# A change to a kernel

A Trainium2 kernel in raw Bass. Each change is traced through the code before it is run; then its result is given, and at the end why.

## The inputs

The reference program's inputs, by name, type and shape:

~~~text
x: float32 [8, 128, 128]
ctx_768: float32 [8, 77, 96]
L0_xattn_q_w: float32 [128, 128]
L0_xattn_q_b: float32 [128]
L0_xattn_kv_w: float32 [96, 256]
L0_xattn_kv_b: float32 [256]
L0_xattn_proj_w: float32 [128, 128]
L0_xattn_proj_b: float32 [128]
L0_ffn_norm_scale: float32 [128]
L0_ffn_wg: float32 [128, 16]
L0_ffn_bg: float32 [16]
L0_ffn_w1: float32 [16, 128, 256]
L0_ffn_b1: float32 [16, 256]
L0_ffn_w2: float32 [16, 128, 128]
L0_ffn_b2: float32 [16, 128]
L1_xattn_Wq: float32 [128, 1024]
L1_xattn_Wk: float32 [96, 1024]
L1_xattn_Wv: float32 [96, 1024]
L1_xattn_Wo: float32 [1024, 128]
L1_xattn_bo: float32 [128]
L1_ffn_Wr: float32 [128, 8]
L1_ffn_br: float32 [8]
L1_ffn_W1: float32 [8, 128, 512]
L1_ffn_b1: float32 [8, 512]
L1_ffn_W2: float32 [8, 512, 128]
L1_ffn_b2: float32 [8, 128]
~~~

## The kernel

This version passes the check below. Parts that the changes do not touch are left out, as marked.

~~~python
from contextlib import ExitStack
import numpy as np
import concourse.bass as bass
from concourse import mybir
ALU = mybir.AluOpType
ACT = mybir.ActivationFunctionType
F32 = mybir.dt.float32
I32 = mybir.dt.int32
U32 = mybir.dt.uint32
AX_X = mybir.AxisListType.X
B = 8
T = 128
D = 128
M = 77
# ... lines 15 to 41 left out
C_ONE = C_LT + 128
C_IOTA = C_ONE + 128
C_HEAD = C_IOTA + 48
# ... lines 45 to 48 left out
C_ALL = C_NH + 1
def shape_constants():
# ... lines 51 to 55 left out
    c[:, C_IOTA:C_IOTA + 48] = np.arange(48)
# ... lines 57 to 204 left out
def build(nc, x, ctxT, cst, q_w, q_b, kv_w, kv_b, proj_w, proj_b, norm_s, wg, bg, wp0, b2_0,
# ... lines 206 to 210 left out
    with ExitStack() as ctx:
        def sb(name, shape, dt=F32):
            return ctx.enter_context(nc.sbuf_tensor(name, shape, dt))
        def sem(name):
            return ctx.enter_context(nc.semaphore(name))
        bank = {n: ctx.enter_context(nc.psum_tensor(f"bank_{n}", [128, 512], F32))
                for n in ("S0", "S1", "S2", "S3", "T0", "T1", "O", "M")}
        filled = {n: sem(f"filled_{n}") for n in bank}
        freed = {n: sem(f"freed_{n}") for n in bank}
        C = sb("C", [128, C_ALL])
        ident = C[:, C_ID:C_ID + 128]
        before = C[:, C_LT:C_LT + 128]
        ones = C[:, C_ONE:C_ONE + 128]
# ... lines 224 to 243 left out
        Wv_sb = sb("Wv_sb", [DC, 1024])
        Wo_sb = sb("Wo_sb", [128, 8, 128])
        bo_sb = sb("bo_sb", [128, 128])
        Wr_sb = sb("Wr_sb", [128, 8])
        br_sb = sb("br_sb", [128, 8])
        b21_sb = sb("b21_sb", [8, 128])
        wr_l, br_l, b2_l = (wg_sb, Wr_sb), (bg_sb, br_sb), (b20_sb, b21_sb)
        keys1 = sb("keys1", [128, 8 * 2 * B * M])
        K1 = keys1[:].rearrange("p (c k m) -> p c k m", c=8, k=2)
        a0, a1, a2 = GH * B * M, GH * B * M + B * T, GH * B * M + B * T + B * NH * (HD[0] + 1)
        assert a2 <= 4 * 2 * B * M
        KX0 = keys1[:, 0:a0].rearrange("p (j c) -> p j c", j=GH)
        QT0 = keys1[:, a0:a1]
        V0 = keys1[0:M, a1:a2].rearrange("p (b h d) -> p b h d", b=B, h=NH)
        shared = sb("shared", [128, max([B * NH * (HD[1] + 1), NH * B * M] + [DEPTH[n] * WCOL[n] for n in range(2)])])
        V1 = shared[0:M, 0:B * NH * (HD[1] + 1)].rearrange("p (b h d) -> p b h d", b=B, h=NH)
        KF0 = shared[:, 0:NH * B * M].rearrange("p (h c) -> p h c", h=NH)
        w0 = shared[:, 0:DEPTH[0] * WCOL[0]].rearrange("p (u c) -> p u c", c=WCOL[0])
        w1 = shared[:, 0:DEPTH[1] * WCOL[1]].rearrange("p (u c) -> p u c", c=WCOL[1])
        XT1 = sb("XT1", [128, 128])
        QT1 = sb("QT1", [128, 2, 8, 128])
        XT0 = QT1[:, 0, :, :].rearrange("p c t -> p (c t)")
        scratch = sb("scratch", [128, 2 * NG * GM])
        P = scratch[:].rearrange("p (s g c) -> p s g c", s=2, g=NG)
        PT = sb("PT", [M, NG, GH * 128])
        negmax = sb("negmax", [128, NG, GH])
        recip = sb("recip", [128, NG, NH])
        OS = sb("OS", [128, 2, NH * 64])
        OT = sb("OT", [128, 8, 128])
        XNT = sb("XNT", [128, 128])
        zeros = sb("zeros", [128, 128])
        warm = sb("warm", [128, 512], mybir.dt.bfloat16)
        st6 = sb("st6", [128, B, 6])
        mv = sb("mv", [128, B, 2])
        var_eps = sb("var_eps", [128, B])
        rstd = sb("rstd", [128, B])
        rms = sb("rms", [128, B])
        rrms = sb("rrms", [128, B])
        lg = sb("lg", [128, 16])
        top8 = sb("top8", [128, 8])
        idx8 = sb("idx8", [128, 8], U32)
        vdif = sb("vdif", [128, B, 8])
        vexp = sb("vexp", [128, B, 8])
        vsum = sb("vsum", [128, B])
        vrec = sb("vrec", [128, B])
        gates = sb("gates", [128, B, 4])
        hot = sb("hot", [128, B, 4, 16])
        mask = sb("mask", [128, B, 16])
        mcum = sb("mcum", [128, B, 16])
        posm = sb("posm", [128, 16])
        prod = sb("prod", [128, 4, 16])
        slot_f = sb("slot_f", [128, B, 4])
        slot_u = sb("slot_u", [128, B, 4], U32)
        gfp = sb("gfp", [128, B, 4, 16])
        gf = sb("gf", [128, B, 16])
        mexp = sb("mexp", [128, 64])
        act_c = sb("act_c", [128, 1])
        act_bc = sb("act_bc", [128, 128])
        pos_c = sb("pos_c", [128, 1])
        ohj = sb("ohj", [128, 48])
        table = sb("table", [1, 96], I32)
        region_shift = sb("region_shift", [128, 16])
        red = sb("red", [128, B, 4])
        yslot = sb("yslot", [128, B, 4], U32)
        gfT = sb("gfT", [16, B * 128])
        G = sb("G", [128, 2, 4, 128])
        xin = sb("xin", [128, 8, 128])
        xeT = sb("xeT", [128, 8, 128])
        ha, hb, th, hu = (scratch[:, 512 * n:512 * n + 512].rearrange("p (u t) -> p u t", u=4) for n in range(4))
        hs = sb("hs", [128, 8, 128])
        h1 = (ha, hb)
        yo = sb("yo", [128, 8, 128])
        ld_x = [sem(f"ld_x{n}") for n in range(2)]
        ld_a = sem("ld_a")
        ld_b = sem("ld_b")
        ld_c = sem("ld_c")
        dve_step = sem("dve_step")
        pool_step = sem("pool_step")
        ones_v = sem("ones_v")
        zero_set = sem("zero_set")
        warm_ready = sem("warm_ready")
        keys_zeroed = sem("keys_zeroed")
        keys1_zeroed = sem("keys1_zeroed")
        keys_spread = [sem(f"keys_spread{n}") for n in range(2)]
        zeroed = [sem(f"zeroed{n}") for n in range(REGION + 1)]
        xb_ready = sem("xb_ready")
        ln_stats = sem("ln_stats")
        ln_rstd = sem("ln_rstd")
        xa_ready = sem("xa_ready")
        exp_done = sem("exp_done")
        rt_stats = sem("rt_stats")
        rt_rstd = sem("rt_rstd")
        xn_ready = sem("xn_ready")
        vdif_ready = sem("vdif_ready")
        vexp_ready = sem("vexp_ready")
        mask_ready = sem("mask_ready")
        slot_ready = sem("slot_ready")
        scattered = [sem(f"scattered{n}") for n in range(2)]
        gf_ready = sem("gf_ready")
        mexp_ready = sem("mexp_ready")
        act_ready = sem("act_ready")
        ohj_ready = sem("ohj_ready")
        yslot_ready = sem("yslot_ready")
        base_ready = sem("base_ready")
        gathered = [sem(f"gathered{n}") for n in range(2)]
        gathered_1 = [sem(f"gathered_1_{b}") for b in range(B)]
        combined = sem("combined")
        x_in = [[sem(f"x_in{n}_{q}") for q in range(RING)] for n in range(2)]
        w_in = [[sem(f"w_in{n}_{q}") for q in range(DEPTH[n])] for n in range(2)]
        bias_up = sem("bias_up")
        th_ready = sem("th_ready")
        hs_ready = sem("hs_ready")
        y_out = [[sem(f"y_out{n}_{half}") for half in range(2)] for n in range(2)]
        ha_ready = sem("ha_ready")
        hu_ready = sem("hu_ready")
        out_done = sem("out_done")
        def J(b, *what):
            return job[(b, *what)]
        def product(what, layer, b, n=0):
            bk = bank_of(what, layer, b, n)
            return bk, J(bk, what, layer, b, n)
        def pvjob(layer, b, g):
            return product("pv", layer, b, g if layer else 0)
        def tbank(q):
            return f"T{q % 2}"
        def hbank(q):
            return f"S{q % 4}"
        def ybank(q):
            return ("O", "M")[q % 2]
        def unit_use(bk, layer, i, d, q):
            per = DEPTH[layer] // LOOP_SHARE[bk]
            return i * per + (J(bk, "loop", layer) + per * d + q // LOOP_SHARE[bk] + 1)
        def unit_count(layer, i, d, q, ring=1):
            return i * (DEPTH[layer] // ring) + (DEPTH[layer] * d + q) // ring + 1
        def expert_loop(engine, step, layer, deepest):
            for p in range(DEPTH[layer]):
                step(0, p, True, False)
            with engine.Fori(1, TURNS[layer]) as i:
                for p in range(DEPTH[layer]):
                    step(i, p, False, False)
            for p in range(deepest):
                step(TURNS[layer], p, False, True)
        def at(layer, p, lag, first, last):
            d, q = (p - lag) // DEPTH[layer], (p - lag) % DEPTH[layer]
            if first and d < 0 or last and d >= 0:
                return None
            return d, q
        def load_tokens(engine, layer, i, p, first):
            unit = UNIT[layer]
            row = engine.value_load(table[0:1, bass.ds(i * DEPTH[layer] + p, 1)], min_val=0, max_val=REGION * E[layer])
            row = engine.snap(row * 128)
            before_it = at(layer, p, RING, first, False)
            if before_it:
                engine.wait_ge(filled[tbank(p)], unit_use(tbank(p), layer, i, *before_it))
            r = p % RING
            engine.dma_start(xin[:, unit * r:unit * r + unit, :],
                             xs_dram[bass.ds(row, 128 * unit), :].rearrange("(u p) d -> p u d", p=128))\
                .then_inc(x_in[layer][r], 16)
        def load_weights(engine, layer, i, d, q, first):
            wp, wbuf = ((wp0, w0), (wp1, w1))[layer]
            ex = engine.value_load(table[0:1, bass.ds(i * DEPTH[layer] + (DEPTH[layer] * d + q + UNITS[layer]), 1)],
                                   min_val=0, max_val=E[layer] - 1)
            if not first:
                engine.wait_ge(filled[ybank(q)], unit_use(ybank(q), layer, i, d - 1, q))
            engine.dma_start(wbuf[:, q, :], wp[bass.ds(ex, 1), :, :].rearrange("e p n -> p (e n)"))\
                .then_inc(w_in[layer][q], 16)
        block = ctx.enter_context(nc.Block())
        @block.sync
        def _(sp):
# ... lines 413 to 424 left out
            for n in range(2):
                sp.wait_ge(freed[f"T{n}"], J(f"T{n}", "k0", n))
                cols = slice(4 * M * n, 4 * M * (n + 1))
# ... lines 428 to 430 left out
            sp.wait_ge(zero_set, 1)
            xz = xs_dram[0:REGION * E[0] * 128, :].rearrange("(e r p) d -> r p e d", r=REGION, p=128)
            for r in range(REGION):
                sp.dma_start(xz[r], zeros[:, None, :].to_broadcast([128, E[0], D])).then_inc(zeroed[r], 16)
            sp.dma_start(xs_dram[REGION * E[0] * 128:rows, :].rearrange("(u p) d -> p u d", p=128),
                         zeros[:, None, :].to_broadcast([128, 2, D])).then_inc(zeroed[REGION], 16)
            sp.dma_start(Wk_sb[:], Wk).then_inc(ld_c, 16)
            sp.dma_start(Wv_sb[:], Wv).then_inc(ld_c, 16)
            sp.dma_start(Wq_sb[:], Wq).then_inc(ld_c, 16)
            sp.dma_start(Wo_sb[:], Wo).then_inc(ld_c, 16)
            sp.dma_start(bo_sb[:], bo.partition_broadcast(128)).then_inc(ld_c, 16)
            sp.dma_start(Wr_sb[:], Wr).then_inc(ld_c, 16)
            sp.dma_start(br_sb[:], br.partition_broadcast(128)).then_inc(ld_c, 16)
            sp.dma_start(b21_sb[:], b2_1).then_inc(ld_c, 16)
            for layer in range(2):
                sp.wait_ge(freed["O"], J("O", "table", layer))
                def step(i, p, first, last):
                    if first and p == 0:
                        for q in range(EARLY[layer]):
                            load_weights(sp, layer, i, 0, q, first)
                        sp.wait_ge(scattered[layer], 16 * B * TOPK[layer])
                        sp.wait_ge(zeroed[REGION], 16)
                    if p % RING == 0:
                        load_tokens(sp, layer, i, p, first)
                    if not (first and p < EARLY[layer]):
                        load_weights(sp, layer, i, 0, p, first)
                expert_loop(sp, step, layer, 0)
            for n in range(2):
                for half in range(2):
                    sp.wait_ge(y_out[n][half], 16 * STORES[n])
            sp.wait_ge(out_done, 16 * B)
        @block.gpsimd
        def _(pool):
            steps = [0]
            def link(ins):
                steps[0] += 1
                ins.then_inc(pool_step, 1)
                pool.wait_ge(pool_step, steps[0])
            nc.gpsimd.memset(zeros[:], 0.0).then_inc(zero_set, 1)
            nc.gpsimd.memset(V0[:], 1.0).then_inc(ones_v, 1)
            nc.gpsimd.memset(KF0[:, 0:8, :], 0.0).then_inc(keys_zeroed, 1)
            def rsqrt_eps(dst, tmp, src, n):
                link(nc.gpsimd.tensor_scalar(tmp, src, EPS, None, ALU.add))
                return nc.gpsimd.tensor_tensor(dst, tmp, C[:, C_NH:C_NH + 1].to_broadcast([128, n]) if n > 1 else C[:, C_NH:C_NH + 1], ALU.pow)
            pool.wait_ge(ld_a, LD_A)
            pool.wait_ge(ln_stats, 1)
            rsqrt_eps(rstd[:], var_eps[:], mv[:, :, 1], B).then_inc(ln_rstd, 1)
            pool.wait_ge(ld_b, LD_B)
            for b in range(B):
                nc.gpsimd.tensor_tensor(XB[:, b, :], X[:, b, :], pb_sb[:], ALU.add).then_inc(xb_ready, 1)
            nc.gpsimd.memset(K1[:, 4:8, :, :], 0.0).then_inc(keys1_zeroed, 1)
            def route_rstd(layer, b):
                pool.wait_ge(rt_stats, layer * B + b + 1)
                if layer == 0:
                    link(rsqrt_eps(rstd[:, b:b + 1], var_eps[:, b:b + 1], mv[:, b, 1:2], 1))
                    link(nc.gpsimd.tensor_scalar(rms[:, b:b + 1], mv[:, b, 1:2], rstd[:, b:b + 1], rstd[:, b:b + 1],
                                                 ALU.mult, ALU.mult))
                    rsqrt_eps(rrms[:, b:b + 1], var_eps[:, b:b + 1], rms[:, b:b + 1], 1).then_inc(rt_rstd, 1)
                else:
                    rsqrt_eps(rstd[:, b:b + 1], var_eps[:, b:b + 1], mv[:, b, 1:2], 1).then_inc(rt_rstd, 1)
            def scatter(layer, b):
                pool.wait_ge(slot_ready, layer * B + b + 1)
                if layer == 0:
                    pool.wait_ge(zeroed[b], 16)
                for k in range(TOPK[layer]):
                    nc.gpsimd.indirect_dma_start(
                        out=xs_dram, out_offset=bass.IndirectOffsetOnAxis(ap=slot_u[:, b, k:k + 1], axis=0),
                        in_=XN[:, b, :], in_offset=None).then_inc(scattered[layer], 16)
            def gather(layer, b):
                if b >= 2 and layer == 0:
                    pool.wait_ge(combined, b - 1)
                for k in range(TOPK[layer]):
                    nc.gpsimd.indirect_dma_start(
                        out=G[:, b % 2, k, :] if layer == 0 else G[:, b // 4, b % 4, :],
                        out_offset=None, in_=ys_dram[layer],
                        in_offset=bass.IndirectOffsetOnAxis(ap=yslot[:, b, k:k + 1], axis=0))\
                        .then_inc(gathered[b % 2] if layer == 0 else gathered_1[b], 16)
            def ln_pow(b):
                pool.wait_ge(ln_stats, b + 2)
                rsqrt_eps(rstd[:, b:b + 1], var_eps[:, b:b + 1], mv[:, b, 1:2], 1).then_inc(ln_rstd, 1)
# ... lines 511 to 516 stand in the diff
                def step(i, p, first, last):
                    where = at(layer, p, 2, first, last)
                    if layer == 0 and where:
                        d, q = where
                        pool.wait_ge(w_in[0][q], 16 * i + 16 * (d + 1))
                        nc.gpsimd.tensor_tensor(w0[:, q, 385:386], w0[:, q, 385:386], ones[:, 0:1], ALU.add)\
                            .then_inc(bias_up, 1)
                    if not last and p % RING > 0:
                        load_tokens(pool, layer, i, p, first)
                return step
            pool.wait_ge(freed["O"], J("O", "table", 0))
            pool.wait_ge(scattered[0], 16 * B * TOPK[0])
            pool.wait_ge(zeroed[REGION], 16)
            expert_loop(pool, expert_steps(0), 0, 2)
            pool.wait_ge(yslot_ready, 1)
            for half in range(2):
                pool.wait_ge(y_out[0][half], 16 * STORES[0])
            nc.gpsimd.memset(V1[:, :, :, HD[1]:HD[1] + 1], 1.0).then_inc(ones_v, 1)
            gather(0, 0)
            gather(0, 1)
            ln_pow(0)
            gather(0, 2)
            ln_pow(1)
            for b in range(B - 1):
                if b + 3 < B:
                    gather(0, b + 3)
                if b + 2 < B:
                    ln_pow(b + 2)
                if 0 <= b - 1:
                    route_rstd(1, b - 1)
                if 0 <= b - 2:
                    scatter(1, b - 2)
            route_rstd(1, B - 2)
            route_rstd(1, B - 1)
            for b in range(B - 3, B):
                scatter(1, b)
            pool.wait_ge(freed["O"], J("O", "table", 1))
            pool.wait_ge(scattered[1], 16 * B * TOPK[1])
            expert_loop(pool, expert_steps(1), 1, 0)
            pool.wait_ge(yslot_ready, 2)
            for half in range(2):
                pool.wait_ge(y_out[1][half], 16 * STORES[1])
            pool.wait_ge(combined, B)
            for b in range(B):
                gather(1, b)
        @block.scalar
        def _(act):
            act.dma_start(C[:], cst).then_inc(ld_a, 16)
            act.dma_start(ctx_sb[:], ctxT).then_inc(ld_a, 16)
            act.dma_start(kvw_sb[:], kv_w).then_inc(ld_a, 16)
            act.dma_start(kvb_sb[:], kv_b).then_inc(ld_a, 16)
            def copy_out(bk, n, dst, src, func=ACT.Copy, **kw):
                act.wait_ge(filled[bk], n)
                nc.scalar.activation(dst, src, func, **kw).then_inc(freed[bk], 1)
            act.wait_ge(ld_a, LD_A)
            act.wait_ge(ones_v, 1)
            for n in range(2):
                bk = ("O", "M")[n]
                copy_out(bk, J(bk, "v0", n), V0[:, 4 * n:4 * n + 4, :, 0:8],
                         bank[bk][0:M, :].rearrange("p (b h d) -> p b h d", b=4, h=NH))
            copy_out("S0", J("S0", "xT0", 0), XT0[:, 0:512], bank["S0"][:])
            copy_out("T0", J("T0", "q0", 0), QT0[:, 0:512], bank["T0"][:], ACT.Identity, bias=qb_sb[:, 0:1])
            def exps(layer, b, g):
                act.wait_ge(freed[f"S{g}"], J(f"S{g}", "scores", layer, b, g))
                pg = P[:, b % 2, g, :]
                nc.scalar.activation(pg, pg, ACT.Exp, scale=float(HD[layer]) ** -0.5).then_inc(exp_done, 1)
            def pT_out(layer, b, g):
                if b > 0:
                    bk, n = pvjob(layer, b - 1, g)
                    act.wait_ge(filled[bk], n)
                elif layer:
                    bk, n = pvjob(0, B - 1, g)
                    act.wait_ge(filled[bk], n)
                bk = f"T{g % 2}"
                copy_out(bk, J(bk, "pT", layer, b, g), PT[:, g, :], bank[bk][0:M, :])
            def xT_out(b):
                if b > 0:
                    act.wait_ge(filled["M"], J("M", "q", b - 1, 1))
                copy_out("M", J("M", "xT", b), XT1[:], bank["M"][:, 0:128])
            def q_out(b, n):
                if b >= 2:
                    act.wait_ge(filled["S3"], J("S3", "scores", 1, b - 2, 3))
# ... lines 599 to 622 left out
            def k1_out(start, count):
                if start == 0:
                    act.wait_ge(keys1_zeroed, 1)
                for n in range(start, start + count):
                    bk = f"S{n % 4}"
                    c, half = n // 2, n % 2
                    act.wait_ge(filled[bk], J(bk, "k1", n))
                    for k in range(2):
                        r = slice(64 * k, 64 * k + 64)
                        ins = nc.scalar.activation(K1[r, c, k, 308 * half:308 * half + 308], bank[bk][r, 0:308],
                                                   ACT.Copy)
                    ins.then_inc(freed[bk], 1)
            def attention_0():
                for g in range(NG):
                    exps(0, 0, g)
                for b in range(B + 2):
                    now, following, last, routed = b < B, b + 1 < B, 0 <= b - 1 < B, 0 <= b - 2 < B
                    if now:
                        pT_out(0, b, 0)
                    if b == B + 1:
                        k1_out(5, 3)
                    if routed:
                        xnT_out(0, b - 2)
                    if not now:
                        k1_out(0 if b == B else 8, 1)
                    if now:
                        pT_out(0, b, 1)
                    if following:
                        exps(0, b + 1, 0)
                    if last:
                        oT_out(0, b - 1, 0)
                    if b == B:
                        k1_out(1, 1)
                    if now:
                        pT_out(0, b, 2)
                    if following:
                        exps(0, b + 1, 1)
                    if routed:
                        gate_exps(0, b - 2)
                    if not now:
                        k1_out(2 if b == B else 9, 3 if b == B else 2)
                    if now:
                        pT_out(0, b, 3)
                    if following:
                        exps(0, b + 1, 2)
                        exps(0, b + 1, 3)
            def attention_1():
                for g in range(NG):
                    exps(1, 0, g)
                for b in range(B - 1):
                    last, routed = 0 <= b - 1, 0 <= b - 2
                    pT_out(1, b, 0)
                    xT_out(b + 1)
                    pT_out(1, b, 1)
                    if last:
                        oT_out(1, b - 1, 0)
                    q_out(b + 1, 0)
                    q_out(b + 1, 1)
                    pT_out(1, b, 2)
                    if last:
                        oT_out(1, b - 1, 1)
                    exps(1, b + 1, 0)
                    pT_out(1, b, 3)
                    exps(1, b + 1, 1)
                    if routed:
                        xnT_out(1, b - 2)
                        gate_exps(1, b - 2)
                    exps(1, b + 1, 2)
                    exps(1, b + 1, 3)
                pT_out(1, B - 1, 0)
                pT_out(1, B - 1, 1)
                oT_out(1, B - 2, 0)
                oT_out(1, B - 2, 1)
                pT_out(1, B - 1, 2)
                pT_out(1, B - 1, 3)
                xnT_out(1, B - 3)
                oT_out(1, B - 1, 0)
                oT_out(1, B - 1, 1)
                gate_exps(1, B - 3)
                xnT_out(1, B - 2)
                xnT_out(1, B - 1)
                gate_exps(1, B - 2)
                gate_exps(1, B - 1)
            def gT_out(layer):
                for n in range(2):
                    bk = f"T{n}"
# ... lines 709 to 720 stand in the diff
                def step(i, p, first, last):
                    if not last:
                        before_it = at(layer, p, RING, first, False)
                        if before_it:
                            hbk = hbank(before_it[1])
                            act.wait_ge(filled[hbk], unit_use(hbk, layer, i, *before_it))
                        tb = tbank(p)
                        act.wait_ge(filled[tb], unit_use(tb, layer, i, 0, p))
                        x0 = unit * (p % RING)
                        nc.scalar.activation(xeT[:, x0:x0 + unit, :],
                                             bank[tb][:, 0:w].rearrange("p (u t) -> p u t", u=unit), ACT.Copy)\
                            .then_inc(freed[tb], 1)
                    where = at(layer, p, LAG_H[layer], first, last)
                    if layer == 0 and where:
                        d, q = where
                        s2 = slice(2 * (q % 2), 2 * (q % 2) + 2)
                        act.wait_ge(ha_ready, unit_count(0, i, d, q))
                        nc.scalar.activation(th[:, s2, :], ha[:, s2, :], ACT.Tanh, scale=ALPHA / 2)\
                            .then_inc(th_ready, 1)
                    where = at(layer, p, LAG_Y[layer], first, last)
                    if where:
                        d, q = where
                        yb, r = ybank(q), q % RING
                        half = r // 2
                        if layer == 0 and q % 2 == 0 and (not first or q >= RING):
                            act.wait_ge(y_out[0][half], 16 * unit_count(0, i, d, q, RING) - 16)
                        act.wait_ge(filled[yb], unit_use(yb, layer, i, d, q))
                        nc.scalar.activation(yo[:, unit * r:unit * r + unit, :],
                                             bank[yb][:, 0:w].rearrange("p (u t) -> p u t", u=unit),
                                             ACT.Copy, scale=(0.5, 1.0)[layer]).then_inc(freed[yb], 1)
                        if q % 2 == 1:
                            for written in (q - 1, q):
                                act.wait_ge(freed[ybank(written)], unit_use(ybank(written), layer, i, d, written))
                            act.dma_start(
                                ys_dram[layer][bass.ds(i * (DEPTH[layer] * w) + (DEPTH[layer] * d + q - 1) * w, 2 * w), :]
                                .rearrange("(u p) d -> p u d", p=128),
                                yo[:, 2 * half * unit:2 * (half + 1) * unit, :]).then_inc(y_out[layer][half], 16)
                            if layer == 1 and not (last and q + 1 >= DEPTH[layer]) and not (first and q + 1 < RING):
                                act.wait_ge(y_out[layer][1 - half], 16 * unit_count(layer, i, d, q + 1, RING) - 16)
                return step
            expert_loop(act, expert_steps(0), 0, LAG_Y[0])
            gT_out(0)
            for n in range(16):
                bk = f"S{n % 4}"
                b, half = n // 2, n % 2
                copy_out(bk, J(bk, "v1", n), V1[:, b, 8 * half:8 * half + 8, 0:64],
                         bank[bk][0:M, :].rearrange("p (h d) -> p h d", h=8))
            xT_out(0)
            q_out(0, 0)
            q_out(0, 1)
            attention_1()
            expert_loop(act, expert_steps(1), 1, LAG_Y[1])
            gT_out(1)
            for b in range(B):
                act.wait_ge(combined, B + b + 1)
                act.dma_start(out[b], X[:, b, :]).then_inc(out_done, 16)
        @block.vector
        def _(dve):
            steps = [0]
            def link(ins):
                steps[0] += 1
                ins.then_inc(dve_step, 1)
                dve.wait_ge(dve_step, steps[0])
            def stats(src, b):
                link(nc.vector.bn_stats(st6[:, b, :], src))
                return nc.vector.bn_aggr(mv[:, b, :], st6[:, b, :])
            nc.vector.memset(warm[:], 0.0).then_inc(warm_ready, 1)
            nc.vector.memset(KF0[:, 8:16, :], 0.0).then_inc(keys_zeroed, 1)
            for b in range(B):
                dve.wait_ge(ld_x[b // 4], 16)
                ins = stats(X[:, b, :], b)
            ins.then_inc(ln_stats, 1)
            def keys_out(n):
                bk = f"T{n}"
                dve.wait_ge(filled[bk], J(bk, "k0", n))
                for j in range(GH):
                    ins = nc.vector.tensor_scalar(KX0[:, j, 308 * n:308 * n + 308], bank[bk][:, 0:308],
                                                  kvb_sb[:, 0:1], C[:, C_HEAD + j:C_HEAD + j + 1], ALU.add, ALU.mult)
                ins.then_inc(freed[bk], 1)
            dve.wait_ge(ld_a, LD_A)
# ... lines 801 to 808 left out
            def shift(layer, b, g):
# ... lines 810 to 818 left out
                nc.vector.tensor_tensor(P[:, b % 2, g, :].rearrange("p (h m) -> p h m", h=GH), sc,
                                        negmax[:, g, :, None].to_broadcast([128, GH, M]), ALU.add)\
                    .then_inc(freed[bk], 1)
            def pv_out(layer, b, g):
                bk, n = pvjob(layer, b, g)
# ... lines 824 to 835 left out
                nc.vector.tensor_tensor(dst, o[:, :, 0:d], recip[:, g, 0:heads, None].to_broadcast([128, heads, d]),
# ... lines 837 to 847 left out
            def normed(layer, b):
                dve.wait_ge(rt_rstd, layer * B + b + 1)
# ... lines 850 to 857 left out
            def choose(layer, b):
# ... lines 859 to 869 left out
                link(nc.vector.tensor_tensor(hot[:, b, 0:k, 0:e],
                                             C[:, None, C_IOTA:C_IOTA + e].to_broadcast([128, k, e]),
                                             idx8[:, 0:k, None].to_broadcast([128, k, e]), ALU.is_equal))
# ... lines 873 to 882 left out
            def place(layer, b):
# ... lines 884 to 886 left out
                nc.vector.tensor_tensor(posm[:, 0:e], bank[bk][:, 0:e], C[:, C_RB:C_RB + e], ALU.add)\
                    .then_inc(freed[bk], 1)
                dve.wait_ge(freed[bk], n)
                link(nc.vector.tensor_tensor(prod[:, 0:k, 0:e], hot[:, b, 0:k, 0:e],
                                             posm[:, None, 0:e].to_broadcast([128, k, e]), ALU.mult))
# ... lines 892 to 981 left out
            def tables(layer):
# ... lines 983 to 987 left out
                nc.vector.tensor_copy(mexp[:].rearrange("p (e t) -> p e t", t=cand),
                                      mcum[:, B - 1, 0:e, None].to_broadcast([128, e, cand]))\
# ... lines 990 to 992 left out
                if k > 1:
                    link(nc.vector.tensor_tensor(gates[:, :, 0:k], vexp[:, :, 0:k],
                                                 vrec[:, :, None].to_broadcast([128, B, k]), ALU.mult))
# ... lines 996 to 998 left out
                nc.vector.tensor_tensor(act_c[0:nc_, :], bank["O"][0:nc_, 0:1], C[0:nc_, o:o + 1], ALU.is_gt)\
                    .then_inc(freed["O"], 1)
                dve.wait_ge(freed["O"], J("O", "count", layer))
                nc.vector.tensor_scalar(act_bc[0:nc_, :], C[0:nc_, C_ONE:C_ONE + 128], act_c[0:nc_, :], None, ALU.mult)\
# ... lines 1003 to 1006 left out
                nc.vector.tensor_scalar(ohj[0:nc_, 0:nt], C[0:nc_, C_IOTA:C_IOTA + nt], pos_c[0:nc_, :],
# ... lines 1008 to 1014 left out
                nc.vector.tensor_tensor(region_shift[:, 0:e], bank["M"][:, 0:e], C[:, C_RB:C_RB + e], ALU.subtract)\
                    .then_inc(freed["M"], 1)
                dve.wait_ge(freed["M"], J("M", "start", layer))
                for b in range(B):
                    ins = nc.vector.tensor_tensor(gfp[:, b, 0:k, 0:e], hot[:, b, 0:k, 0:e],
                                                  region_shift[:, None, 0:e].to_broadcast([128, k, e]), ALU.mult)
# ... lines 1021 to 1026 left out
                for b in range(B):
                    ins = nc.vector.tensor_tensor(gfp[:, b, 0:k, 0:e], hot[:, b, 0:k, 0:e],
                                                  gates[:, b, 0:k, None].to_broadcast([128, k, e]), ALU.mult)
# ... lines 1030 to 1045 left out
            def expert_steps(layer):
                def step(i, p, first, last):
# ... lines 1048 to 1058 left out
                    if scaled:
                        d, q = scaled
                        number = unit_count(0, i, d, q)
                        m2, r = slice(2 * (q % 2), 2 * (q % 2) + 2), q % RING
                        dve.wait_ge(th_ready, number)
                        nc.vector.scalar_tensor_tensor(hu[:, m2, :], th[:, m2, :], 1.0, ha[:, m2, :],
                                                       ALU.add, ALU.mult).then_inc(hu_ready, 1)
                    if hidden:
                        dh, qh = hidden
                        hbk = hbank(qh)
                        s2 = slice(2 * (qh % 2), 2 * (qh % 2) + 2)
                        h = bank[hbk][:, :].rearrange("p (half u t) -> p half u t", half=2, u=2)
                        dve.wait_ge(filled[hbk], unit_use(hbk, 0, i, dh, qh))
                        nc.vector.tensor_scalar(ha[:, s2, :], h[:, 0, :, :], w0[:, qh, 384:385], LIMIT,
                                                ALU.add, ALU.min).then_inc(ha_ready, 1)
                    if scaled:
                        dve.wait_ge(hu_ready, number)
                        nc.vector.scalar_tensor_tensor(hs[:, 2 * r:2 * r + 2, :], hb[:, m2, :], 1.0 - LIMIT,
                                                       hu[:, m2, :], ALU.max, ALU.mult).then_inc(hs_ready, 1)
                    if hidden:
                        dve.wait_ge(bias_up, unit_count(0, i, dh, qh))
                        if not first or p > LAG_HS:
                            dve.wait_ge(hs_ready, unit_count(0, i, dh, qh) - 2)
                        nc.vector.tensor_scalar(hb[:, s2, :], h[:, 1, :, :], w0[:, qh, 385:386], LIMIT + 1.0,
                                                ALU.add, ALU.min).then_inc(freed[hbk], 1)
                return step
            expert_loop(dve, expert_steps(0), 0, LAG_HS)
            base(0)
            dve.wait_ge(ld_c, LD_C)
            combine(0, 0)
            combine(0, 1)
            attn_norm(0)
            attn_norm(1)
            attention_1()
            tables(1)
            expert_loop(dve, expert_steps(1), 1, LAG_H[1])
            base(1)
            for b in range(B):
                combine(1, b)
        @block.tensor
        def _(pe):
            def use(bk, n):
                if n > 1:
                    pe.wait_ge(freed[bk], n - 1)
                return bank[bk]
            def keep_clock(o, n=1):
                for _ in range(n):
                    nc.tensor.matmul(o[:], warm[:, 0:128], warm[:], start=True, stop=True)
            pe.wait_ge(warm_ready, 1)
            keep_clock(bank["T0"], WARM[0])
            pe.wait_ge(ld_a, LD_A)
            for n in range(2):
                bk = f"T{n}"
                o = use(bk, J(bk, "k0", n))
                nc.tensor.matmul(o[:, 0:308], kvw_sb[:, 0:128], ctx_sb[:, 308 * n:308 * n + 308],
                                 start=True, stop=True).then_inc(filled[bk], 1)
            for n in range(2):
                bk = ("O", "M")[n]
                o = use(bk, J(bk, "v0", n))
                for c in range(4):
                    b = 4 * n + c
                    ins = nc.tensor.matmul(o[0:M, 128 * c:128 * c + 128], ctx_sb[:, M * b:M * b + M],
                                           kvw_sb[:, 128:256], start=True, stop=True)
                ins.then_inc(filled[bk], 1)
            for n in range(2):
                bk = f"S{n}"
                o = use(bk, J(bk, "xT0", n))
                keep_clock(o, WARM[1])
                for c in range(4):
                    pe.wait_ge(xa_ready, 4 * n + c + 1)
                    ins = nc.tensor.transpose(o[:, 128 * c:128 * c + 128], XA[:, 4 * n + c, :], ident)
                ins.then_inc(filled[bk], 1)
            def q0(n):
                bk = f"T{n}"
                o = use(bk, J(bk, "q0", n))
                keep_clock(o, WARM[2])
                pe.wait_ge(freed[f"S{n}"], J(f"S{n}", "xT0", n))
                nc.tensor.matmul(o[:], qw_sb[:], XT0[:, 512 * n:512 * n + 512], start=True, stop=True)\
                    .then_inc(filled[bk], 1)
            q0(0)
            def scores(layer, b, groups=range(NG)):
                if layer == 0 and b % 4 == 0 and groups[0] == 0:
                    pe.wait_ge(freed[f"T{b // 4}"], J(f"T{b // 4}", "q0", b // 4))
                    pe.wait_ge(keys_spread[b // 4], 16 * NG)
# ... lines 1143 to 1149 stand in the diff
                    o = use(f"S{g}", J(f"S{g}", "scores", layer, b, g))
                    if layer == 0:
                        ins = nc.tensor.matmul(o[:, 0:GM], QT0[:, T * b:T * b + T],
                                               KF0[:, GH * g:GH * g + GH, M * b:M * b + M], start=True, stop=True)
                    else:
                        for c in (2 * g, 2 * g + 1):
                            ins = nc.tensor.matmul(o[:, 2 * M * (c % 2):2 * M * (c % 2 + 1)], QT1[:, b % 2, c, :],
                                                   K1[:, c, :, M * b:M * b + M], start=True, stop=True)
                    ins.then_inc(filled[f"S{g}"], 1)
            def probsT(layer, b, g):
                bk = f"T{g % 2}"
                o = use(bk, J(bk, "pT", layer, b, g))
                pe.wait_ge(exp_done, NG * (B * layer + b) + g + 1)
                for j in range(GH):
                    ins = nc.tensor.transpose(o[0:M, 128 * j:128 * j + 128], P[:, b % 2, g, M * j:M * j + M], ident)
                ins.then_inc(filled[bk], 1)
            def pv(layer, b, g):
                bk, n = pvjob(layer, b, g)
                if layer or g == 0:
                    use(bk, n)
                if layer == 0 and b == 0 and g == 0:
                    for m in range(2):
                        pe.wait_ge(freed[("O", "M")[m]], J(("O", "M")[m], "v0", m))
                if layer == 1 and b == 0 and g == 0:
                    pe.wait_ge(ones_v, 2)
                    for m in range(4):
                        pe.wait_ge(freed[f"S{m}"], J(f"S{m}", "v1", 12 + m))
                tb = f"T{g % 2}"
                pe.wait_ge(freed[tb], J(tb, "pT", layer, b, g))
                d = HD[layer] + 1
                for j in range(GH):
                    h = GH * g + j
                    c = j if layer else h
                    v = (V0, V1)[layer]
                    ins = nc.tensor.matmul(bank[bk][:, d * c:d * c + d], PT[:, g, 128 * j:128 * j + 128],
                                           v[:, b, h, :], start=True, stop=True)
                if layer or g == NG - 1:
                    ins.then_inc(filled[bk], 1)
            def outT(layer, b, n):
                bk, number = product("oT", layer, b, n)
                o = use(bk, number)
                for g in (range(2 * n, 2 * n + 2) if layer else (0,)):
                    pk, done = pvjob(layer, b, g)
                    pe.wait_ge(freed[pk], done)
                if layer:
                    for c in range(4):
                        cc = 4 * n + c
                        ins = nc.tensor.transpose(o[:, 128 * c:128 * c + 128], OS[:, b % 2, 128 * cc:128 * cc + 128],
                                                  ident)
                else:
                    ins = nc.tensor.transpose(o[:, 0:128], OS[:, b % 2, 0:128], ident)
                ins.then_inc(filled[bk], 1)
            def proj(layer, b):
                bk, number = product("proj", layer, b)
                o = use(bk, number)
                for n in range(1 + layer):
                    tk, done = product("oT", layer, b, n)
                    pe.wait_ge(freed[tk], done)
                if layer == 0:
                    if b == 0:
                        pe.wait_ge(ld_b, LD_B)
                    ins = nc.tensor.matmul(o[:, 0:128], OT[:, 0, :], pw_sb[:], start=True, stop=True)
                else:
                    for c in range(8):
                        ins = nc.tensor.matmul(o[:, 0:128], OT[:, c, :], Wo_sb[:, c, :], start=(c == 0), stop=(c == 7))
                ins.then_inc(filled[bk], 1)
            def xnT(layer, b):
                bk, number = product("xnT", layer, b)
                o = use(bk, number)
                pe.wait_ge(xn_ready, layer * B + b + 1)
                nc.tensor.transpose(o[:, 0:128], XN[:, b, :], ident).then_inc(filled[bk], 1)
            def logits(layer, b):
                bk, number = product("logits", layer, b)
                o = use(bk, number)
                tk, done = product("xnT", layer, b)
                pe.wait_ge(freed[tk], done)
                nc.tensor.matmul(o[:, 0:E[layer]], XNT[:], wr_l[layer][:], start=True, stop=True)\
                    .then_inc(filled[bk], 1)
            def rank(layer, b):
                bk, number = product("rank", layer, b)
# ... lines 1230 to 1239 left out
                nc.tensor.transpose(o[:, 0:128], XA[:, b, :], ident).then_inc(filled["M"], 1)
# ... lines 1241 to 1357 left out
            def tables(layer):
# ... lines 1359 to 1370 left out
                nc.tensor.matmul(ps[0:n, 0:1], C[0:n, C_LT:C_LT + n], act_c[0:n, :], start=True, stop=True)\
# ... lines 1372 to 1376 left out
                nc.tensor.matmul(ps[0:1, 0:nt], C[0:n, o + 1:o + 2], ohj[0:n, 0:nt], start=True, stop=True)
                nc.tensor.matmul(ps[0:1, nt:2 * nt], C[0:n, o + 2:o + 3], ohj[0:n, 0:nt], start=True, stop=True)\
                    .then_inc(filled["O"], 1)
                ps = use("M", J("M", "start", layer))
                nc.tensor.matmul(ps[:, 0:e], act_bc[0:n, :], C[0:n, o + 3:o + 3 + e], start=True, stop=True)\
# ... lines 1382 to 1513 left out
~~~

## The check

Each version is built for the chip and then run in the instruction-level simulator with its race detector on. The run must end, and the outputs must be finite and agree with the reference within bounds. A version can fail by a data race, a semaphore race, a deadlock, NaN or inf, wrong values, a read of memory that it has not written, or a refusal by the build. The simulator fills memory that was never written with NaN and refuses most reads of bytes that still belong to an earlier tile.

## Change 1, to the kernel above

~~~diff
--- before.py
+++ after.py
@@ -511,6 +511,10 @@
             for b in range(B + 2):
                 if 0 <= b - 1 < B:
                     route_rstd(0, b - 1)
+                if b == B + 1:
+                    bk, n = pvjob(0, B - 1, 0)
+                    pool.wait_ge(filled[bk], n)
+                    nc.gpsimd.memset(K1[64:128, 0:4, 0, :], 0.0).then_inc(keys1_zeroed, 1)
                 if 0 <= b - 2 < B:
                     scatter(0, b - 2)
             def expert_steps(layer):
@@ -709,12 +713,9 @@
                     copy_out(bk, J(bk, "gT", layer, n), gfT[0:E[layer], 512 * n:512 * n + 512],
                              bank[bk][0:E[layer], :])
             attention_0()
+            nc.scalar.activation(K1[0:64, 0:4, 1, :], C[0:64, None, C_IOTA:C_IOTA + 1].to_broadcast([64, 4, B * M]),
+                                 ACT.Copy).then_inc(keys1_zeroed, 1)
             k1_out(11, 5)
-            for k in range(2):
-                r = slice(64 * (1 - k), 64 * (1 - k) + 64)
-                ins = nc.scalar.activation(K1[r, 0:4, k, :], C[r, None, C_IOTA:C_IOTA + 1].to_broadcast([64, 4, B * M]),
-                                           ACT.Copy)
-            ins.then_inc(keys1_zeroed, 1)
             def expert_steps(layer):
                 unit = UNIT[layer]
                 w = 128 * unit
@@ -1143,7 +1144,7 @@
                 if layer == 1:
                     pe.wait_ge(freed["M"], J("M", "q", b, groups[-1] // 2))
                     if b == 0:
-                        pe.wait_ge(keys1_zeroed, 2)
+                        pe.wait_ge(keys1_zeroed, 3)
                         for n in range(4):
                             pe.wait_ge(freed[f"S{n}"], J(f"S{n}", "k1", 12 + n))
                 for g in groups:
~~~

### Trace

1. The diff, hunk by hunk.
- Hunk 1 (GpSimd): at `b == B + 1` adds a wait on `filled[bk]` for `pvjob(0, B - 1, 0)` and `memset(K1[64:128, 0:4, 0, :], 0.0)` with `keys1_zeroed` +1, between the `route_rstd` and `scatter` branches.
- Hunk 2 (ScalarE): the two-trip zeroing loop after `k1_out(11, 5)` goes; one activation writing `K1[0:64, 0:4, 1, :]`, `keys1_zeroed` +1, is placed before `k1_out(11, 5)`.
- Hunk 3 (TensorE): the layer-1 wait in `scores` goes from `keys1_zeroed >= 2` to `>= 3`.

2. Byte map of `keys1`. `K1` is `p (c k m)` with c=8, k=2, m = B*M = 616, so chunk c covers columns 1232c to 1232c+1231. GH is not printed, but `PT` is `[M, NG, GH * 128]` copied from a 512-column bank, so GH = 4; `HD[0]` = 8 from `0:8`, NH = 16 from `KF0[:, 8:16, :]`. Then a0 = 2464, a1 = 3488, a2 = 3488 + 8*16*9 = 4640, within the assert's 4928. `KX0` is 0:2464 (c = 0, 1), `QT0` is 2464:3488, `V0` is 3488:4640 on partitions 0:77.
- New memset, partitions 64:128, k=0: columns 0:616, 1232:1848 (`KX0`), 2464:3080 (`QT0`, batches 0 to 4), 3696:4312 (`V0`, partitions 64:77, 144 columns per batch, so batches 1 to 5).
- Moved activation, partitions 0:64, k=1: 616:1232, 1848:2464 (`KX0`), 3080:3696 (`QT0` batches 4 to 7, `V0` batches 0, 1), 4312:4928 (`V0` batches 5 to 7).

3. Coverage and values. The old loop wrote k=0 on partitions 64:128 and k=1 on 0:64. The two new writes cover exactly those. The activation reads `C[:, C_IOTA]`, which is `np.arange(48)[0]` = 0.0, loaded under `act.wait_ge(ld_a, LD_A)`. `k1_out` writes k=0 on 0:64 and k=1 on 64:128, disjoint from both. The memset is SBUF fp32, starting at partition 64, so GpSimd's lack of PSUM access does not bear on it; it only waits on a bank's semaphore.

4. Does the memset overwrite bytes TensorE still reads? The wait is on `pvjob(0, 7, 0)`. In `pv`, layer 0 increments `filled[bk]` only at `g == NG - 1`, and `pvjob` maps every layer-0 g to n=0, so the count is reached when the last matmul of `pv(0, 7, 3)` completes. The Trainium skill, "TensorE: Matmul & The Clock Gate", states that matmuls start and end in program order. All `V0` reads of earlier batches precede it only if the TensorE schedule issues them earlier; that schedule is left out, but ScalarE's `pT_out(0, b, g)` waits on `pvjob(layer, b - 1, g)` before producing `PT` for batch b, which chains pv(0) through pv(7). `QT0` reads: `pv(0, 7, 3)` waits `freed[tb]` of pT, which follows `probsT`, `exp_done`, `freed[S3]` and the `scores` matmul of batch 7; earlier batches chain through `use(f"S{g}", ...)`. Those readers are finished.

5. `KX0` accesses. DVE writes it in `keys_out`; SP waits `freed[f"T{n}"]` for `k0` and its DMAs stand in left-out lines. `scores` waits `keys_spread[b // 4] >= 16 * NG` at b = 0 and 4, both before `pv(0, 7, 3)`. The reader of `KX0` is unprinted, so only this much is shown: the spread into the score keys has completed by then. ScalarE's `copy_out` writes to `V0` and `QT0` are waited on by TensorE (`freed` of `v0`, `q0`) before use, hence before the memset. GpSimd's own `memset(V0[:], 1.0)` is ordered through `ones_v`, ScalarE, TensorE.

6. The moved activation. It stays after `attention_0()`. At b = 8, `k1_out(1, 1)` already writes `K1` chunk 0 after `oT_out(0, 7, 0)` (body left out); `outT` waits `freed[pk]` of `pvjob(0, 7, 0)`, so a copy of that bank follows pv(0, 7). At b = 9, `xnT_out(0, 7)` and `k1_out(5, 3)` follow. `k1_out(5, 3)` writes c = 2, 3, on top of `QT0` and `V0`, earlier on the same queue, so ScalarE is past those readers before the new position. Its neighbours, n = 10 and n = 11, write c = 5: no overlap. The removed block held no waits, only one increment.

7. The semaphore `keys1_zeroed`. Increments: (a) GpSimd `memset(K1[:, 4:8, :, :])`, (b) new GpSimd memset, (c) ScalarE activation. Total 3. TensorE waits `>= 3`, met only by all three, after which `scores(1, 0)` reads `K1`.
The other wait is `act.wait_ge(keys1_zeroed, 1)` in `k1_out(0, 1)` at b = 8. Could (b) or (c) meet it in place of (a)? (c) is later on ScalarE's own queue. (b) is not ordered after that wait: its gate is pv(0, 7), `route_rstd(0, 7)` at b = 8 and `scatter(0, 6)`. So (b) may land before or after ScalarE's wait. It changes the meaning only if (b) can come before (a).

8. Is (b) ordered after (a)? The Trainium skill, "GPSIMD Engine Reference", warns that consecutive Pool instructions are no barrier between Q7 cores, though each core is FIFO and completion needs all eight. After (a), `route_rstd(0, 0)` runs `link(...)` three times over `[128, 1]` operands; each waits `pool_step` for completion of a later instruction on all cores, which each core reaches only after its share of (a). That happens at b = 1, eight trips before (b). At the wait the value is therefore 1 or 2, and in both cases includes (a). The wait guards the c = 4:8 writes (n = 8 onwards), and that protection holds. How the detector treats an unordered later increment on a `>=` wait, the Trainium skill does not say.

9. Deadlock? GpSimd at b = 9 has already passed `rt_stats >= 8` in `route_rstd(0, 7)`, routing of batch 7, which lies downstream of its attention output; the printed `proj`/`outT` waits put pv(0, 7) before that output. The new wait is then met on arrival. pv(0, 7) needs nothing from `scatter(0, 7)` in the printed lines. `filled[bk]` gains another waiter and may have counted higher; its increments all come from TensorE in order. (b) and (c) both precede `expert_loop` on their engines, which layer 1 follows, so the count of 3 is reachable.

10. Timing side effects: `scatter(0, 7)` is issued behind the memset and `k1_out(11, 5)` behind a 2464-element copy. Both consumers wait by semaphore (`scattered`, `freed[S*]`). No allocation changes.

11. Weighing. No printed access is left unordered, the zeroed regions are unchanged and the count matches. The riskiest new access is the memset over `V0` and `QT0` bytes, closed by `pool.wait_ge(filled[bk], n)` on the last layer-0 pv. The residual risk is a semaphore-race report on `act.wait_ge(keys1_zeroed, 1)`, answered by the `link` waits between (a) and (b). The forecast is a pass.

Verdict before the run: it passes the check (chance of passing: 80 in 100).

### Result

The version failed with a data race.

~~~text
RaceCondition: Serialization hazard (Pool instruction with Q7 core 4 writing SBUF partitions 64-79 then Pool instruction with Q7 core 0 writing SBUF partitions 64-79): the earlier instruction is Pool instruction #83 and engine Pool is only synchronized with Pool instructions through #82 when the current instruction issues; two Q7 cores both reading, or both writing, the same 16 SBUF partitions at the same time can corrupt data and hang the Pool engine (seen on trn2 hardware). Make the Pool engine wait for the earlier instruction's completion before it issues the current one.
Earlier instruction:
I-871 :  PL TensorTensor wait:S[pool_step]>=33 out=[dt.float32@rrms_set+7:[[8, 128], [1, 1]]] in=[dt.float32@var_eps_set+7:[[8, 128], [1, 1]], dt.float32@C_set+490:[[491, 128], [1, 1]]] op=AluOpType.pow  update:S[rt_rstd]++1
Current instruction:
I-887 :  PL Memset wait:S[filled_O]>=9 out=[dt.float32@keys1_set+630784:[[9856, 64], [1232, 4], [1, 616]]] mode=Const constant=0  update:S[keys1_zeroed]++1
~~~

## Trying a fix

The message pairs Pool instruction #83, the last `pow` of `route_rstd(0, 7)` on `rrms`, with the new `memset(K1[64:128, 0:4, 0, :], 0.0)`. The `pow` starts at partition 0, so core 4 writes 64-79; the memset starts at partition 64, so core 0 writes them. `link` covers work through #82, while #83 only increments `rt_rstd`, on which Pool never waits. The added memset sets the fault off. The repair must supply #83's completion: `rt_rstd >= B`, reached by exactly eight increments. The same slip stands behind the memset: the first `w0` bias `tensor_tensor` covers all 128 partitions. Waiting there for `keys1_zeroed >= 2` could be met by ScalarE's increment instead; all three increments leave no ambiguity, hence 3 before the layer-0 `expert_loop`.

~~~diff
--- before.py
+++ after.py
@@ -515,4 +515,5 @@
                     bk, n = pvjob(0, B - 1, 0)
                     pool.wait_ge(filled[bk], n)
+                    pool.wait_ge(rt_rstd, B)
                     nc.gpsimd.memset(K1[64:128, 0:4, 0, :], 0.0).then_inc(keys1_zeroed, 1)
                 if 0 <= b - 2 < B:
@@ -532,4 +533,5 @@
             pool.wait_ge(scattered[0], 16 * B * TOPK[0])
             pool.wait_ge(zeroed[REGION], 16)
+            pool.wait_ge(keys1_zeroed, 3)
             expert_loop(pool, expert_steps(0), 0, 2)
             pool.wait_ge(yslot_ready, 1)
~~~

Pool compute work on both sides of the memset is now separated from it by completed increments. The first wait needs only Pool's own earlier work. The second needs ScalarE to finish `attention_0()` and its copy, which precede its expert loop; a deadlock would need left-out TensorE work there to depend on Pool's expert steps, which is unlikely. Scatter descriptor work beside the memset and unprinted `KX0` readers remain the smaller risks. A pass is expected. Chance of passing: 86 in 100.

The patched version passed the check.

The pass confirms the pair of waits as a whole. Neither was run alone, nor was the patched version run on a chip. `rt_rstd >= B` supplies the missing completion. `keys1_zeroed >= 3` orders more than needed: Pool needs the memset's completion, not ScalarE's copy. A separate semaphore for ScalarE's increment would avoid this. The forecast guessed at left-out TensorE lines.

## Why change 1 failed

The deciding rule comes from the message: two Q7 cores must not both write, or both read, the same 16 partitions at once, whatever the bytes. The printed GpSimd compute instructions of the passing kernel all start at partition 0, which keeps each core on the same partitions. The Trainium skill, "GPSIMD Engine Reference", states that consecutive Pool instructions are no barrier between cores. The message reports corruption and hangs on trn2.

The trace in hindsight. Steps 3, 4 and 8 never examined the memset's neighbours on its own queue. Step 3 noted "starting at partition 64" and tested only PSUM access; step 4 checked only byte overlap. Step 8 cited the no-barrier warning but applied it only to memsets (a) and (b). Step 11's "No printed access is left unordered" overlooks a hazard that goes by groups of 16 partitions.

The byte map of step 2 (2464, 3488, 4640, 4928) recounts correctly. Step 8's `link(...)` "three times" does not: a layer-0 `route_rstd` links four instructions, two of them inside `rsqrt_eps`. With the one link before the loop, 1 + 4 * 8 gives 33, the `pool_step` count of the message. Step 8's finding that (a) precedes (b) holds. Step 7's claim that (b) is not ordered after ScalarE's wait does not, nor does step 8's "1 or 2". `route_rstd(0, 7)` waits for the routing statistics of batch 7, which step 9 itself places downstream of its attention output. `proj(0, 7)` waits for the bank that ScalarE frees in `oT_out(0, 7, 0)`, and ScalarE reaches that call only after the wait in `k1_out(0, 1)`. The body of `oT_out` and the DVE lines between are left out, but on this chain the wait meets the value 1.

The semaphore risk named in steps 8 and 11 was not reported. For a wait for at least a count, an increment that the wait did not count is safe when it is ordered after the increments that it counted. (b) is ordered after (a), so `act.wait_ge(keys1_zeroed, 1)` stays sound, and the patched version keeps it.

To carry over. When a change adds or moves a GpSimd compute instruction, or changes its start partition, so that another Q7 core reads 16 partitions that an earlier or later Pool compute instruction also reads, or writes 16 partitions that it also writes, check that GpSimd itself waits for completion of the earlier of the two, by a wait or an explicit drain, before it issues the later. This holds even where the bytes are disjoint, and the earlier one need not stand directly in front.
